# A change to a kernel

A Trainium2 kernel in Tile for eight cores. Each change is traced through the code before it is run; then its result is given, and at the end why.

## The inputs

From the reference program:

~~~python
kernel_name = 'mk_recurrent_d1_jaxref_r8_b679c6'
~~~

The reference program's inputs, by name, type and shape, before any split over the cores:

~~~text
L0_attn_x: bfloat16 [2, 2048, 128]
L0_attn_Wq: bfloat16 [128, 1024]
L0_attn_Wk: bfloat16 [128, 1024]
L0_attn_Wv: bfloat16 [128, 1024]
L0_attn_Wb: bfloat16 [128, 8]
L0_attn_Wa: bfloat16 [128, 8]
L0_attn_Wo: bfloat16 [1024, 128]
L0_attn_ln1_w: bfloat16 [128]
L0_attn_ln1_b: bfloat16 [128]
L0_attn_ln2_w: bfloat16 [128]
L0_attn_ln2_b: bfloat16 [128]
L0_attn_W1: bfloat16 [128, 512]
L0_attn_b1: bfloat16 [512]
L0_attn_W2: bfloat16 [512, 128]
L0_attn_b2: bfloat16 [128]
L0_ffn_gate_weight: bfloat16 [32, 128]
L0_ffn_e_score_correction_bias: bfloat16 [32]
L0_ffn_experts_gate_up: bfloat16 [32, 128, 128]
L0_ffn_experts_down: bfloat16 [32, 128, 64]
L0_ffn_shared_gate_w: bfloat16 [128, 128]
L0_ffn_shared_up_w: bfloat16 [128, 128]
L0_ffn_shared_down_w: bfloat16 [128, 128]
~~~

## The kernel

This version passes the check below. Parts that the changes do not touch are left out, as marked.

~~~python
import contextlib
import heapq
import numpy as np
import ml_dtypes
import concourse.bass as bass
from concourse import mybir
from concourse.libnrt import (
    PhysicalAddress,
    TRN2_NUM_CORES_PER_NODE as NODE,
    get_dma_mask_from_physical,
    logical_to_physical_core_id,
)
from concourse.kernels.custom_comms.operand import DstId, remote_transfer
BF = mybir.dt.bfloat16
F32 = mybir.dt.float32
I32 = mybir.dt.int32
AF = mybir.ActivationFunctionType
ALU = mybir.AluOpType
AX = mybir.AxisListType
GROUPS = [list(range(8))]
SHARD = ("core_b", "hbm")
def input_shard_spec():
# ... lines 23 to 34 left out
def _constants():
    p = np.arange(128)[:, None]
    f = np.arange(128)[None, :]
    ident = (p == f).astype(np.float32)
    upper = (p <= f).astype(np.float32)
    strict = (p > f).astype(np.float32)
    eye32 = (p % 32 == np.arange(32)[None, :]).astype(np.float32)
    near = (p < f) & (p // 8 == f // 8)
    far = (p < f) & (p // 32 == f // 32) & (p // 8 != f // 8)
    diag32 = p // 32 == f // 32
    cols = [ident, upper, strict, np.ones((128, 128)), -1.0 * near, -1.0 * far, diag32, eye32]
    return np.concatenate(cols, 1)
LOG = []
WINDOW, COLUMNS = 2.5, 2800
class Plan:
    LAG = {"PE": 0.16, "ACT": 0.10, "DVE": 0.13, "POOL": 0.13}
    def __init__(self, banks):
        self.now, self.seq = 0.0, 0
        self.heap = []
        self.free = {e: 0.0 for e in self.LAG}
        self.wait = []
        self.res = {"bank": banks}
        self.reswait = []
        self.events = {}
        self.evwait = {}
        self.cols = []
        self.filler = None
    def at(self, t, proc, value=None):
        self.seq += 1
        heapq.heappush(self.heap, (t, self.seq, proc, value))
    def spawn(self, prio, gen):
        self.at(self.now, [prio, gen])
    def fire(self, *names):
        for n in names:
            self.events[n] = self.now
            for p in self.evwait.pop(n, []):
                self.at(self.now, p)
    def fire_at(self, t, name):
        def g():
            self.fire(name)
            return
            yield
        self.at(t, [0, g()])
    def resume(self, proc, value):
        try:
            req = proc[1].send(value)
        except StopIteration:
            return
        self.request(proc, req)
# ... lines 84 to 100 left out
    def count(self, n):
        self.cols.append((self.now, n))
    def quiet(self):
        while self.cols and self.cols[0][0] < self.now - WINDOW:
            self.cols.pop(0)
        return sum(n for _, n in self.cols) < COLUMNS
    def returned(self):
        self.res["bank"] += 1
        return
        yield
    def _again(self, proc, req):
        self.request(proc, req)
        return
        yield
# ... lines 115 to 169 left out
    def _then(self, proc, req):
        self.request(proc, req)
        return
        yield
def on(*choices):
    return ("run", [(choices[i], choices[i + 1]) for i in range(0, len(choices), 2)])
def ev(*names):
    return ("ev", names)
BANK, FREE = ("take", "bank"), ("give", "bank")
def kernel(tc, ins, outs):
    nc = tc.nc
    A = lambda n: ins["L0_attn_" + n]
    Fi = lambda n: ins["L0_ffn_" + n]
    const_np = _constants()
    NCONST = const_np.shape[1]
    ctab = nc.inline_tensor(const_np.astype(ml_dtypes.bfloat16), name="ctab")
    comb_dram = nc.dram_tensor("comb_dram", [32, 512], BF)
    rq_dram = nc.dram_tensor("rq_dram", [64, 128], BF)
    with (
        tc.tile_pool(name="sb", bufs=1) as sb,
        tc.tile_pool(name="wk", bufs=2) as wk,
        tc.tile_pool(name="ps", bufs=8, space=bass.MemoryType.PSUM) as ps,
        contextlib.ExitStack() as stack,
    ):
        def bank(dt=F32):
            return ps.tile([128, 512 if dt is F32 else 1024], dt, name="bank", tag="bank")
        def ibank(dt=F32):
            return bank(dt)
        def acc(tag=""):
            return bank()
        slots = [sb.tile([128, 4, 128], BF, name=f"slots{g}") for g in range(4)]
        ev0 = sb.tile([128, 8, 384], BF, name="ev0")
        ev1 = sb.tile([128, 8, 128], BF, name="ev1")
        moe = sb.tile([128, 8, 768], BF, name="moe")
        cc = stack.enter_context(
            tc.collective(replica_groups=GROUPS, shared_outs=[s[:] for s in slots] + [ev0[:], ev1[:], moe[:]], sems=7))
        pid = nc.sync.partition_id()
        gu_sb = sb.tile([128, 2, 2, 128], BF, name="gu_sb")
        guv = Fi("experts_gate_up").rearrange("(p e) (s i) h -> e i p s h", e=2, s=2)
        dn_sb = sb.tile([128, 4, 64], BF, name="dn_sb")
        x_sb = sb.tile([128, 16, 128], BF, name="x_sb")
# ... lines 211 to 213 left out
        cst = sb.tile([128, NCONST], BF, name="cst")
        nc.scalar.dma_start(cst[:], ctab[:, :])
        rows = sb.tile([8, 128], BF, name="rows")
# ... lines 217 to 219 left out
        wk_sb = sb.tile([128, 256], BF, name="wk_sb")
        wq_sb = sb.tile([128, 256], BF, name="wq_sb")
        wv_sb = sb.tile([128, 256], BF, name="wv_sb")
        wba = sb.tile([128, 4], BF, name="wba")
        wo_sb = sb.tile([128, 2, 128], BF, name="wo_sb")
        nc.sync.dma_start(wk_sb[:], A("Wk")[:, :])
        nc.sync.dma_start(wba[:, 0:2], A("Wa")[:, :])
        nc.sync.dma_start(wba[:, 2:4], A("Wb")[:, :])
        nc.sync.dma_start(wq_sb[:], A("Wq")[:, :])
        nc.sync.dma_start(wv_sb[:], A("Wv")[:, :])
        nc.sync.dma_start(wo_sb[:], A("Wo").rearrange("(h v) d -> v h d", v=128))
        x_own = sb.tile([128, 4, 128], BF, name="x_own")
        nc.sync.dma_start(x_own[:].unsqueeze(2), A("x")[0].rearrange("(g j p) d -> p g j d", j=4, p=128)[:, :, bass.ds(pid & 3, 1), :])
        gw_sb = sb.tile([32, 128], BF, name="gw_sb")
        nc.sync.dma_start(gw_sb[:], Fi("gate_weight")[:, :])
        ebias = sb.tile([128, 32], BF, name="ebias")
        nc.sync.dma_start(ebias[:], Fi("e_score_correction_bias").rearrange("(o e) -> o e", o=1).to_broadcast([128, 32]))
        sg_sb = sb.tile([128, 3, 128], BF, name="sg_sb")
# ... lines 238 to 244 left out
        w1_sb = sb.tile([128, 512], BF, name="w1_sb")
        w2_sb = sb.tile([128, 4, 128], BF, name="w2_sb")
        b2_sb = sb.tile([1, 128], BF, name="b2_sb")
# ... lines 248 to 260 left out
        pl = Plan(8)
        pl.res.update(ktok=2, inv=3, sg=4, hm=3, ut=3)
        def mm(out, lhsT, rhs, **kw):
            pl.count(out.free_size() * lhsT.partition_size() / 128)
            nc.tensor.matmul(out, lhsT, rhs, **kw)
        def tr(out, in_, idn):
            pl.count(out.free_size() * in_.partition_size() / 128)
            nc.tensor.transpose(out, in_, idn)
        def filler():
            mm(bank()[:], ident, cst[:, 0:512], start=True, stop=True)
        def warm():
            yield ev("dma.cst")
            pl.filler = filler
            yield ev("gelu33")
            pl.filler = None
        def copy(eng, dst, src):
            if eng == "ACT":
                nc.scalar.copy(dst, src)
            else:
                nc.vector.tensor_copy(dst, src)
        def us(g, h=None):
            return slice(8 * g, 8 * g + 8) if h is None else slice(8 * g + 4 * h, 8 * g + 4 * h + 4)
        def units(g, h):
            return list(enumerate(range(8 * g + 4 * h, 8 * g + 4 * h + 4)))
        def v4(t):
            return t[:].rearrange("p (u t) -> p u t", u=4)
        def u8(t):
            return t.rearrange("p (h j) -> p h j", h=8)
        def bc(t, g, n=128):
            return t[:, 8 * g : 8 * g + 8].unsqueeze(2).to_broadcast([128, 8, n])
        def rsqrt(v, n, name, out):
            t = sb.tile([128, n], I32, name=name)
            a = sb.tile([128, n], F32, name=name + "a")
            yield on("DVE", 0.1)
            nc.vector.tensor_scalar(t[:], v.bitcast(I32), 1, None, op0=ALU.logical_shift_right)
            yield on("DVE", 0.1)
            nc.vector.tensor_scalar(t[:], t[:], -1, 0x5F3759DF, op0=ALU.mult, op1=ALU.add)
            y = t[:].bitcast(F32)
            for _ in range(2):
                yield on("DVE", 0.1)
                nc.vector.scalar_tensor_tensor(a[:], y, -0.5, y, op0=ALU.mult, op1=ALU.mult)
                yield on("DVE", 0.1)
                nc.vector.tensor_tensor(a[:], a[:], v, op=ALU.mult)
                yield on("DVE", 0.1)
                nc.vector.scalar_tensor_tensor(y, a[:], 1.5, y, op0=ALU.add, op1=ALU.mult)
            out.append(y)
        PHASES = [
            ("natural_log_exp_and_others", []),
            ("silu_and_others", ["ln.done"]),
            ("natural_log_exp_and_others", [f"k.act{g}{h}" for g in range(4) for h in range(2)]),
            ("silu_and_others", [f"D{g}{h}" for g in range(4) for h in range(2)] + ["G.act"]),
            ("gelu_and_others", ["moe.act"]),
        ]
        def phases():
            for i, (name, needs) in enumerate(PHASES):
                yield ev(*needs)
                yield on("ACT", 1.28)
                nc.scalar.preload_act_table_set(name)
                pl.fire(f"P{i}")
        vecf = sb.tile([128, 8], F32, name="vecf")
        TF = [sb.tile([128, 8, 128], BF, name=f"TF{g}") for g in range(4)]
        st = sb.tile([128, 20, 6], F32, name="st")
        lnw = sb.tile([128, 3, 20], F32, name="lnw")
        z = x_sb
        nT = sb.tile([128, 2048], BF, name="nT", tag="nt_gg")
        vt = sb.tile([128, 20], F32, name="vt")
        rs = sb.tile([128, 16], F32, name="rs")
        nmr = sb.tile([128, 16], F32, name="nmr")
        kT = sb.tile([128, 32, 128], BF, name="kT")
        qT = sb.tile([128, 32, 128], BF, name="qT")
        vT = sb.tile([128, 32, 128], BF, name="vT")
        sqk = sb.tile([128, 32, 128], BF, name="sqk")
        sqq = sb.tile([128, 32, 128], BF, name="sqq")
        gz = sb.tile([128, 16, 4], F32, name="gz")
        Lx = sb.tile([128, 4, 32], F32, name="Lx")
        Gx = sb.tile([128, 4, 32], F32, name="Gx")
        GC, ksc, nrm = Gx[:, 1, :], Gx[:, 2, :], Gx[:, 3, :]
        nG = sb.tile([128, 32], F32, name="nG")
        la = sb.tile([128, 4, 2, 4], BF, name="la")
        laf = la[:].rearrange("p g h c -> p (g h c)")
        lsb = sb.tile([128, 4, 2, 4], F32, name="lsb")
        ls32 = sb.tile([128, 32], F32, name="ls32")
        ga = sb.tile([128, 64], F32, name="ga")
        gl = sb.tile([128, 64], F32, name="gl")
        ls = sb.tile([128, 64], F32, name="ls")
        gzf = gz[:].rearrange("p c g -> p (c g)")
        laM = sb.tile([128, 32, 128], BF, name="laM")
        lss = sb.tile([128, 64], F32, name="lss")
        lnc = sb.tile([128, 32], F32, name="lnc")
        lnb = sb.tile([128, 2, 32], BF, name="lnb")
        lnT = sb.tile([64, 128], BF, name="lnT")
        RQ = sb.tile([128, 2, 32, 128], BF, name="RQ")
        AT = sb.tile([128, 32, 128], BF, name="AT")
        PT = sb.tile([128, 32, 128], BF, name="PT")
        Rk = sb.tile([128, 32, 128], BF, name="Rk")
        ktil = sb.tile([128, 32, 128], BF, name="ktil")
        VV, GCI, GQ, WnT = vT, laM, sqq, sqk
        rq = sb.tile([128, 64], BF, name="rq")
        rqT = sb.tile([64, 128], BF, name="rqT")
        xn = sb.tile([128, 4, 128], F32, name="xn")
        ident32 = sb.tile([128, 128], F32, name="ident32")
        xnT32 = sb.tile([128, 512], F32, name="xnT32")
        xnT = sb.tile([128, 512], BF, name="xnT")
        gwT = sb.tile([128, 32], F32, name="gwT")
        shT = sb.tile([128, 3, 128], BF, name="shT")
        sc = sb.tile([128, 4, 32], F32, name="sc")
        def layer_norm():
            for c in range(16):
                yield ev(f"dma.x{c // 4}")
                yield on("DVE", 0.2)
                nc.vector.bn_stats(st[:, c, :], x_sb[:, c, :])
            s = slice(0, 16)
            yield on("DVE", 0.3)
            nc.vector.tensor_tensor(lnw[:, 0, s], st[:, s, 1], st[:, s, 4], op=ALU.add)
            nc.vector.tensor_tensor(lnw[:, 1, s], st[:, s, 1], st[:, s, 4], op=ALU.subtract)
            nc.vector.tensor_tensor(lnw[:, 2, s], st[:, s, 2], st[:, s, 5], op=ALU.add)
            yield on("DVE", 0.1)
            nc.vector.scalar_tensor_tensor(lnw[:, 1, s], lnw[:, 1, s], 32.0, lnw[:, 1, s], op0=ALU.mult, op1=ALU.mult)
            yield on("DVE", 0.1)
            nc.vector.tensor_tensor(lnw[:, 2, s], lnw[:, 1, s], lnw[:, 2, s], op=ALU.add)
            yield on("DVE", 0.1)
            nc.vector.tensor_scalar(vt[:, s], lnw[:, 2, s], (1.0 + 1e-5) / 128.0, 1e-10, op0=ALU.mult, op1=ALU.add)
            yield ev("P0")
            yield on("ACT", 0.12)
            nc.scalar.activation(rs[:], vt[:, s], AF.Ln)
            yield on("ACT", 0.12)
            nc.scalar.activation(rs[:], rs[:], AF.Exp, scale=-0.5)
            pl.fire("ln.done")
            yield on("DVE", 0.1)
            nc.vector.scalar_tensor_tensor(nmr[:], lnw[:, 0, s], -0.5, rs[:], op0=ALU.mult, op1=ALU.mult)
            for c in range(16):
                pl.spawn(2 + 0.1 * (c // 4), normalise(c))
            for g in range(4):
                pl.spawn(2 + 0.1 * g, transpose_n(g))
        def normalise(c):
            eng = yield on("DVE", 0.225, "POOL", 0.36)
            e = nc.gpsimd if eng == "POOL" else nc.vector
            e.tensor_scalar(z[:, c, :], x_sb[:, c, :], rs[:, c : c + 1], nmr[:, c : c + 1], op0=ALU.mult, op1=ALU.add)
            yield ("ev", ())
            pl.fire(f"z{c}")
        def transpose_n(g):
            yield ev(*[f"z{c}" for c in range(4 * g, 4 * g + 4)])
            yield BANK
            zp = bank(BF)
            yield on("PE", 0.26)
            for i in range(4):
                tr(zp[:, 128 * i : 128 * i + 128], z[:, 4 * g + i, :], ident)
            eng = yield on("ACT", 0.62, "DVE", 0.6)
            d = nT[:, 512 * g : 512 * g + 512]
            if eng == "ACT":
                nc.scalar.activation(d, zp[:, 0:512], AF.Identity, scale=vecf[:, 0:1], bias=vecf[:, 1:2])
            else:
                nc.vector.tensor_scalar(d, zp[:, 0:512], vecf[:, 0:1], vecf[:, 1:2], op0=ALU.mult, op1=ALU.add)
            yield FREE
            pl.fire(f"nT{g}")
        def vectors():
            yield ev("dma.rows")
            yield BANK
            vp = bank(BF)
            yield on("PE", 0.05)
            tr(vp[:, 0:8], rows[:], ident[0:8, 0:8])
            yield on("DVE", 0.1)
            nc.vector.tensor_copy(vecf[:], vp[:, 0:8])
            yield FREE
        def project(nm, w, dst, g, h, phase, sq=None):
            yield ev(f"nT{g}", phase)
            yield BANK
            pt = bank()
            yield on("PE", 0.26)
            mm(pt[:], w[:, 128 * h : 128 * h + 128], nT[:, 512 * g : 512 * g + 512], start=True, stop=True)
            yield on("ACT", 0.48)
            nc.scalar.activation(dst[:, us(g, h), :].rearrange("p u t -> p (u t)"), pt[:], AF.Silu)
            yield FREE
            pl.fire(f"{nm}.act{g}{h}")
            if sq is not None:
                eng = yield (on("DVE", 0.34) if nm == "k" or h == 0 else on("POOL", 1.11))
                (nc.gpsimd if eng == "POOL" else nc.vector).tensor_tensor(sq[:, us(g, h), :], dst[:, us(g, h), :], dst[:, us(g, h), :], op=ALU.mult)
                yield ("ev", ())
                pl.fire(f"{nm}.sq{g}{h}")
        def gates():
            yield ev(*[f"nT{g}" for g in range(4)])
            yield BANK
            gp = bank()
            yield on("PE", 0.5)
            for c in range(16):
                mm(gp[:, 4 * c : 4 * c + 4], nT[:, 128 * c : 128 * c + 128], wba[:], start=True, stop=True)
            yield on("DVE", 0.13)
            nc.vector.tensor_copy(gzf, gp[:, 0:64])
            yield FREE
            yield on("ACT", 0.15)
            nc.scalar.activation(ga[:], gzf, AF.Abs)
            yield ev("P2")
            yield on("ACT", 0.15)
            nc.scalar.activation(ga[:], ga[:], AF.Exp, scale=-1.0)
            yield on("ACT", 0.15)
            nc.scalar.activation(gl[:], ga[:], AF.Ln, bias=1.0)
            yield on("DVE", 0.13)
            nc.vector.scalar_tensor_tensor(ls[:], gzf, 0.0, gl[:], op0=ALU.min, op1=ALU.subtract)
            lsv = ls[:].rearrange("p (g c k h) -> p k h g c", g=4, c=4, k=2, h=2)
            yield on("DVE", 0.4)
            for h in range(2):
                nc.vector.tensor_copy(la[:, :, h, :], lsv[:, 0, h])
            for h in range(2):
                nc.vector.tensor_copy(lsb[:, :, h, :], lsv[:, 1, h])
            yield on("DVE", 0.1)
            nc.vector.tensor_copy(ls32[:], laf)
            yield ("ev", ())
            pl.fire("la")
            for g in range(4):
                pl.spawn(4 + g, decay_rows(g))
            yield BANK
            lp = bank()
            yield on("PE", 0.1)
            mm(lp[:, 0:32], upper, laf, start=True, stop=True)
# ... lines 475 to 479 left out
        def decay_rows(g):
            if g % 2 == 0:
                for h in range(2):
                    yield on("DVE", 0.66)
                    for _, u in units(g, h):
                        nc.vector.tensor_scalar(laM[:, u, :], strict, ls32[:, u : u + 1], None, op0=ALU.mult)
                    yield ("ev", ())
                    pl.fire(f"laM{g}{h}")
            else:
                yield on("POOL", 1.9)
                nc.gpsimd.tensor_tensor(
                    laM[:, us(g)], laf[:, us(g)].unsqueeze(2).to_broadcast([128, 8, 128]),
                    strict.unsqueeze(1).to_broadcast([128, 8, 128]), op=ALU.mult)
                yield ("ev", ())
                pl.fire(f"laM{g}0", f"laM{g}1")
        def key_norms():
            yield ev(*[f"k.sq{g}{h}" for g in range(4) for h in range(2)])
            yield BANK
            sp = bank()
            yield on("PE", 0.95)
            for u in range(32):
                mm(sp[:, u : u + 1], sqk[:, u, :], ones[:, 0:1], start=True, stop=True)
            yield on("DVE", 0.1)
            nc.vector.tensor_scalar(lss[:, 0:32], sp[:, 0:32], 1e-6, None, op0=ALU.add)
            yield FREE
            yield ev("P2")
            yield on("ACT", 0.13)
            nc.scalar.activation(lss[:, 0:32], lss[:, 0:32], AF.Ln)
            yield ev("la")
            yield on("DVE", 0.1)
            nc.vector.tensor_tensor(lnc[:], lsb[:].rearrange("p g h c -> p (g h c)"), lss[:, 0:32], op=ALU.subtract)
            yield on("DVE", 0.1)
            nc.vector.tensor_copy(lnb[:, 0, :], lnc[:])
            yield on("DVE", 0.1)
            nc.vector.tensor_tensor(lnb[:, 1, :], lnc[:], lnb[:, 0, :], op=ALU.subtract)
            yield BANK
            tp = bank(BF)
            yield on("PE", 0.06)
            tr(tp[0:64, 0:128], lnb[:].rearrange("p a u -> p (a u)"), ident)
            yield on("DVE", 0.2)
            nc.vector.tensor_copy(lnT[:], tp[0:64, 0:128])
            yield FREE
            pl.fire("lnT")
            yield ev("L")
            yield on("DVE", 0.2)
            nc.vector.tensor_tensor(Lx[:, 2, :], Lx[:, 1, :], Lx[:, 0, :], op=ALU.subtract)
            nc.vector.tensor_scalar(Lx[:, 3, :], lss[:, 0:32], 0.5, None, op0=ALU.mult)
            yield on("DVE", 0.1)
            nc.vector.tensor_tensor(Lx[:, 2, :], Lx[:, 2, :], lnc[:], op=ALU.add)
            yield on("ACT", 0.2)
            nc.scalar.activation(Gx[:], Lx[:], AF.Exp)
            pl.fire("G.act")
            yield on("DVE", 0.1)
# ... lines 533 to 535 left out
        def query_norms():
# ... lines 537 to 540 left out
            for u in range(32):
                mm(sp[:, u : u + 1], sqq[:, u, :], ones[:, 0:1], start=True, stop=True)
            yield on("DVE", 0.1)
            nc.vector.tensor_scalar(lss[:, 32:64], sp[:, 0:32], 1e-6, None, op0=ALU.add)
            yield FREE
            box = []
            yield from rsqrt(lss[:, 32:64], 32, "rqf", box)
            yield on("DVE", 0.2)
            nc.vector.tensor_copy(rq[:, 0:32], box[0])
            nc.vector.tensor_tensor(rq[:, 32:64], box[0], Gx[:, 0, :], op=ALU.mult)
            yield BANK
            tp = bank(BF)
            yield on("PE", 0.06)
            tr(tp[0:64, 0:128], rq[:], ident)
            yield on("DVE", 0.2)
            nc.vector.tensor_copy(rqT[:], tp[0:64, 0:128])
            yield FREE
            nc.sync.dma_start(rq_dram[:, :], rqT[:])
            for g in range(4):
                nc.sync.dma_start(
                    RQ[:, :, us(g), :],
                    rq_dram[:, :].rearrange("(a u) t -> a u t", a=2)[:, us(g), :].unsqueeze(0).to_broadcast([128, 2, 8, 128]))
                pl.fire_at(pl.now + 5.8 + 1.6 * g, f"RQ{g}")
        def decay(g, h):
            yield ev(f"laM{g}{h}", "lnT", "P2")
            yield BANK
            pd = bank()
            yield on("PE", 0.5)
            u0 = 8 * g + 4 * h
            mm(v4(pd), lnT[:], eye32[0:64, u0 : u0 + 4].unsqueeze(2).to_broadcast([64, 4, 128]), start=True, stop=False)
            for i, u in units(g, h):
                mm(pd[:, 128 * i : 128 * i + 128], laM[:, u, :], upper, start=False, stop=i == 3)
            yield on("ACT", 0.48)
            nc.scalar.activation(PT[:, us(g, h), :], v4(pd), AF.Exp)
            yield FREE
            pl.fire(f"D{g}{h}")
        def gram(g, h):
            yield ev(f"k.act{g}{h}", f"laM{g}{h}", "lnT")
            yield BANK
            pg = bank()
            yield on("PE", 0.27)
            for i, u in units(g, h):
                mm(pg[:, 128 * i : 128 * i + 128], kT[:, u, :], kT[:, u, :], start=True, stop=True)
            yield ev(f"D{g}{h}")
            yield on("DVE", 0.6)
            nc.vector.tensor_tensor(AT[:, us(g, h), :], v4(pg), PT[:, us(g, h), :], op=ALU.mult)
            yield FREE
            pl.fire(f"AT{g}{h}")
            yield on("POOL", 1.1)
            nc.gpsimd.tensor_tensor(PT[:, us(g, h), :], PT[:, us(g, h), :], upper4, op=ALU.mult)
            yield ("ev", ())
            pl.fire(f"DM{g}{h}")
        def keys(g):
            yield ev("G", f"k.act{g}0", f"k.act{g}1")
            yield ("take", "ktok")
            yield BANK
            tp = bank(BF)
            yield on("PE", 0.55)
            for i in range(8):
                tr(tp[:, 128 * i : 128 * i + 128], kT[:, 8 * g + i, :], ident)
            ktok = wk.tile([128, 8, 128], BF, name="ktok", tag="ktok")
            eng = yield on("ACT", 0.9, "DVE", 1.13)
            copy(eng, ktok[:].rearrange("p u k -> p (u k)"), tp[:])
            yield FREE
            yield on("POOL", 1.9)
            nc.gpsimd.tensor_tensor(Rk[:, us(g), :], ktok[:], bc(nG, g), op=ALU.mult)
            yield ("ev", ())
            pl.fire(f"Rk{g}")
            yield on("POOL", 1.9)
            nc.gpsimd.tensor_tensor(ktil[:, us(g), :], ktok[:], bc(ksc, g), op=ALU.mult)
            yield ("give", "ktok")
            pl.fire(f"kt{g}")
        def carry(g):
            yield ev("G", f"D{g}0", f"D{g}1")
            yield on("POOL", 1.9)
            nc.gpsimd.tensor_tensor(GCI[:, us(g), :], bc(GC, g), ident.unsqueeze(1).to_broadcast([128, 8, 128]), op=ALU.mult)
            yield ("ev", ())
            pl.fire(f"gc{g}")
        def values(g, h):
            yield ev("G", f"v.act{g}{h}")
            yield BANK
            pv = bank()
            yield on("PE", 0.27)
            for i, u in units(g, h):
                mm(pv[:, 128 * i : 128 * i + 128], vT[:, u, :], wo_sb[:, h, :], start=True, stop=True)
            eng = yield on("ACT", 1.0, "DVE", 0.6)
            if eng == "ACT":
                for i, u in units(g, h):
                    nc.scalar.activation(VV[:, u, :], pv[:, 128 * i : 128 * i + 128], AF.Copy, scale=nrm[:, u : u + 1])
            else:
                u0 = 8 * g + 4 * h
                nc.vector.tensor_tensor(VV[:, us(g, h), :], v4(pv), nrm[:, u0 : u0 + 4].unsqueeze(2).to_broadcast([128, 4, 128]), op=ALU.mult)
            yield FREE
            pl.fire(f"V{g}{h}")
        def queries(g):
            yield ev(f"RQ{g}")
            yield on("DVE", 0.6)
            nc.vector.tensor_tensor(GQ[:, us(g), :], qT[:, us(g), :], RQ[:, 1, us(g), :], op=ALU.mult)
            yield on("DVE", 0.6)
            nc.vector.tensor_tensor(qT[:, us(g), :], qT[:, us(g), :], RQ[:, 0, us(g), :], op=ALU.mult)
            yield ("ev", ())
            pl.fire(f"GQ{g}")
            for h in range(2):
# ... lines 644 to 646 left out
                for i, u in units(g, h):
                    mm(pp[:, 128 * i : 128 * i + 128], kT[:, u, :], qT[:, u, :], start=True, stop=True)
                yield ev(f"DM{g}{h}")
                yield on("DVE", 0.6)
# ... lines 651 to 653 left out
        def inverse(g):
            F = TF[g]
            N64 = F[0:64, :, 64:128]
            yield ("take", "inv")
            Ao = wk.tile([128, 8, 128], BF, name="Ao", tag="Ao", bufs=3)
# ... lines 659 to 665 left out
            X = None
            for k in range(1, 12):
                half = pp[:, 256 * (k % 2) : 256 * (k % 2) + 256]
                hv = u8(half)
                if k <= 7:
# ... lines 671 to 674 left out
                    X = wk.tile([128, 8, 32], BF, name="X", tag="X", bufs=6)
                    eng = yield on("ACT", 0.264, "DVE", 0.335)
                    copy(eng, X[:], hv)
                elif k == 8:
                    G8 = wk.tile([128, 8, 32], BF, name="G8", tag="G8", bufs=3)
# ... lines 680 to 689 left out
                    X = G8
                else:
# ... lines 692 to 695 left out
                    if k < 11:
                        X = wk.tile([128, 8, 32], BF, name="X", tag="X", bufs=6)
                        eng = yield on("ACT", 0.264, "DVE", 0.335)
                        copy(eng, X[:], hv)
                    else:
                        T = wk.tile([128, 2, 8, 32], BF, name="T", tag="T", bufs=3)
# ... lines 702 to 710 left out
            Y = wk.tile([128, 8, 32], BF, name="Y6", tag="Y6", bufs=3)
# ... lines 712 to 718 left out
            if eng == "ACT":
                nc.scalar.activation(Y[:], u8(pp[:, 0:256]), AF.Copy, scale=-1.0)
            else:
                nc.vector.tensor_scalar(Y[:], u8(pp[:, 0:256]), -1.0, None, op0=ALU.mult)
# ... lines 723 to 736 left out
            Y2 = wk.tile([128, 8, 64], BF, name="Y7", tag="Y7")
# ... lines 738 to 741 left out
            if eng == "ACT":
                nc.scalar.activation(Y2[hi, :, :], u8(pq[hi, :]), AF.Copy, scale=-1.0)
            else:
                nc.vector.tensor_scalar(Y2[hi, :, :], u8(pq[hi, :]), -1.0, None, op0=ALU.mult)
# ... lines 746 to 756 left out
        def far(g, Ao):
            for h in range(2):
                eng = yield on("DVE", 0.34, "POOL", 1.1)
                (nc.gpsimd if eng == "POOL" else nc.vector).tensor_tensor(Ao[:, 4 * h : 4 * h + 4, :], AT[:, us(g, h), :], far8.unsqueeze(1).to_broadcast([128, 4, 128]), op=ALU.mult)
            yield ("ev", ())
            pl.fire(f"far{g}")
        def place(g, T, q):
            r = slice(32 * q, 32 * q + 32)
            yield on("POOL", 0.34)
            nc.gpsimd.tensor_copy(TF[g][r, :, r], T[r, 1, :, :])
            if q < 2:
                yield on("POOL", 0.34)
                nc.gpsimd.tensor_copy(TF[g][r, :, 64 + 32 * q : 96 + 32 * q], T[r, 0, :, :])
            yield ("ev", ())
            pl.fire(f"place{g}{q}")
# ... lines 772 to 784 left out
        def wn(g, h):
            yield ev(f"Rk{g}")
            yield BANK
            pw = bank()
            yield on("PE", 0.27)
            for i, u in units(g, h):
                mm(pw[:, 128 * i : 128 * i + 128], Rk[:, u, :], TF[g][:, 4 * h + i, :], start=True, stop=True)
            eng = yield on("ACT", 0.48, "DVE", 0.6)
            copy(eng, WnT[:, us(g, h), :], v4(pw))
            yield FREE
            pl.fire(f"W{g}{h}")
        ys_all = x_sb
        last = {}
        def recurrence():
            S = None
            for g in range(4):
                yield BANK
                py = bank()
                for c in range(4):
                    pair = [8 * g + c, 8 * g + 4 + c]
                    yield ev(f"F{g}", f"V{g}0", f"V{g}1")
                    yield BANK
                    pt = bank()
                    yield on("PE", 0.13)
                    for h, u in enumerate(pair):
                        o = pt[:, 128 * h : 128 * h + 128]
                        mm(o, TF[g][:, u - 8 * g, :], VV[:, u, :], start=h == 0, stop=S is None and h == 1, skip_group_check=True)
                    yield ev(f"W{g}0", f"W{g}1", *([f"S{4 * g + c}"] if S is not None else []))
                    if S is not None:
                        yield on("PE", 0.13)
                        for h, u in enumerate(pair):
                            mm(pt[:, 128 * h : 128 * h + 128], WnT[:, u, :], S[:, h, :], start=False, stop=h == 1, skip_group_check=True)
                    yield ("take", "ut")
                    ut = wk.tile([128, 2, 128], BF, name="ut", tag="ut", bufs=3)
                    eng = yield on("ACT", 0.264, "DVE", 0.335)
                    copy(eng, ut[:], pt[:, 0:256].rearrange("p (h d) -> p h d", h=2))
                    Sn = None
                    if not (g == 3 and c == 3):
                        yield ev(f"kt{g}", f"gc{g}")
                        pt2 = pt
                        yield on("PE", 0.26)
                        for h, u in enumerate(pair):
                            o = pt2[:, 256 + 128 * h : 384 + 128 * h]
                            if S is not None:
                                mm(o, GCI[:, u, :], S[:, h, :], start=True, stop=False)
                            mm(o, ktil[:, u, :], ut[:, h, :], start=S is None, stop=True)
                        Sn = wk.tile([128, 2, 128], BF, name="S", tag="S", bufs=4)
                        pl.spawn(1, state(Sn, pt2, 4 * g + c + 1))
                    else:
                        yield FREE
                    pl.spawn(5, output(g, c, py, pair, S, ut))
                    S = Sn
        def state(Sn, pt, n):
            eng = yield on("ACT", 0.264, "DVE", 0.335)
            copy(eng, Sn[:], pt[:, 256:512].rearrange("p (h d) -> p h d", h=2))
            yield FREE
            pl.fire(f"S{n}")
        def output(g, c, py, pair, S, ut):
            yield ev(f"GQ{g}", f"PT{g}0", f"PT{g}1")
            yield on("PE", 0.26)
            o = py[:, 128 * c : 128 * c + 128]
            if S is not None:
                for h, u in enumerate(pair):
                    mm(o, GQ[:, u, :], S[:, h, :], start=h == 0, stop=False)
            for h, u in enumerate(pair):
                mm(o, PT[:, u, :], ut[:, h, :], start=S is None and h == 0, stop=h == 1)
            yield ("give", "ut")
            if c == 3:
                pl.spawn(3, send(g, py))
        def transfer(arm, dst_rank, src, dst, sem, part):
            lg = arm.logical
            ph = logical_to_physical_core_id(lg - lg % 8 + dst_rank, arm.node_id_4 & 1, trn_type="TRN2")
            pa = PhysicalAddress.from_phys(ph)
            mask = get_dma_mask_from_physical(arm.pa.phys, ph)
            assert mask == 0xFFFF
            return remote_transfer(dst_ids=[DstId(rid=pa.rid, pnc=pa.pnc)], dma_engine_mask=0xF << (4 * part), remote_sem=sem.sem, src=src, dst=dst)
        def send(g, py):
# ... lines 862 to 865 left out
            yield FREE
            yield on("POOL", 0.8)
            for arm in tc.SwitchCoreId([mybir.EngineType.Pool], n=4 * NODE):
                r = arm.logical % 8
# ... lines 870 to 874 left out
        def own_tokens():
# ... lines 876 to 880 left out
            yield on("DVE", 0.3)
            nc.vector.tensor_tensor(lnw[:, 0, s], st[:, s, 1], st[:, s, 4], op=ALU.add)
            nc.vector.tensor_tensor(lnw[:, 1, s], st[:, s, 1], st[:, s, 4], op=ALU.subtract)
            nc.vector.tensor_tensor(lnw[:, 2, s], st[:, s, 2], st[:, s, 5], op=ALU.add)
            yield on("DVE", 0.1)
            nc.vector.scalar_tensor_tensor(lnw[:, 1, s], lnw[:, 1, s], 32.0, lnw[:, 1, s], op0=ALU.mult, op1=ALU.mult)
            yield on("DVE", 0.1)
            nc.vector.tensor_tensor(lnw[:, 2, s], lnw[:, 1, s], lnw[:, 2, s], op=ALU.add)
            yield on("DVE", 0.1)
            nc.vector.tensor_scalar(vt[:, s], lnw[:, 2, s], 1.0 / 128.0, 1e-5, op0=ALU.mult, op1=ALU.add)
            box = []
            yield from rsqrt(vt[:, s], 4, "rso", box)
            ro = box[0]
            nmo = sb.tile([128, 4], F32, name="nmo")
            yield on("DVE", 0.1)
            nc.vector.scalar_tensor_tensor(nmo[:], lnw[:, 0, s], -0.5, ro, op0=ALU.mult, op1=ALU.mult)
            for c in range(4):
                eng = yield on("DVE", 0.25, "POOL", 0.36)
                e = nc.gpsimd if eng == "POOL" else nc.vector
                e.tensor_scalar(xn[:, c, :], x_own[:, c, :], ro[:, c : c + 1], nmo[:, c : c + 1], op0=ALU.mult, op1=ALU.add)
            yield on("DVE", 0.1)
            nc.vector.tensor_copy(ident32[:], ident)
# ... lines 903 to 909 left out
            yield FREE
            yield on("POOL", 0.6)
            nc.gpsimd.tensor_copy(xnT[:], xnT32[:])
            yield ("ev", ())
            pl.fire("xnT")
            yield ev("dma.sg")
            yield BANK
            tp = bank(BF)
            yield on("PE", 0.3)
            for k in range(3):
                tr(tp[:, 128 * k : 128 * k + 128], sg_sb[:, k, :], ident)
            tr(tp[:, 384:416], gw_sb[:], ident[0:32, 0:32])
            yield on("DVE", 0.45)
            nc.vector.tensor_copy(shT[:].rearrange("p a h -> p (a h)"), tp[:, 0:384])
            yield on("DVE", 0.1)
            nc.vector.tensor_copy(gwT[:], tp[:, 384:416])
            yield FREE
            pl.fire("shT")
            yield BANK
            lg = bank()
            yield on("PE", 0.5)
            for c in range(4):
                mm(lg[:, 32 * c : 32 * c + 32], xnT32[:, 128 * c : 128 * c + 128], gwT[:], start=True, stop=True)
            yield ev("P3")
            yield on("ACT", 0.16)
            nc.scalar.activation(sc[:].rearrange("p c e -> p (c e)"), lg[:, 0:128], AF.Tanh, scale=0.5)
            yield FREE
            yield from router()
        def router():
            def op(cost=0.2):
                return on("DVE", cost)
            yield op()
            nc.vector.tensor_scalar(sc[:], sc[:], 0.5, 0.5, op0=ALU.mult, op1=ALU.add)
            sfc = sb.tile([128, 4, 32], F32, name="sfc")
            yield op()
            nc.vector.tensor_tensor(sfc[:], sc[:], ebias[:].unsqueeze(1).to_broadcast([128, 4, 32]), op=ALU.add)
            gs = sb.tile([128, 4, 8], F32, name="gs")
            yield op()
            nc.vector.tensor_reduce(gs[:].rearrange("p c g -> p (c g)"), sfc[:].rearrange("p c (g s) -> p (c g) s", s=4), axis=AX.X, op=ALU.max)
            m8 = sb.tile([128, 4, 8], F32, name="m8")
            gr = sb.tile([128, 4, 8], F32, name="gr")
            yield op(0.4)
            for c in range(4):
                nc.vector.max(m8[:, c, :], gs[:, c, :])
            yield op(0.06)
            nc.vector.memset(m8[:, :, 4:8], 3.0e38)
# ... lines 956 to 960 left out
            mk = sb.tile([128, 4, 32], F32, name="mk")
# ... lines 962 to 970 left out
            sel = sb.tile([128, 4, 32], F32, name="sel")
# ... lines 972 to 978 left out
            tsum = sb.tile([128, 4], F32, name="tsum")
            yield op()
            nc.vector.tensor_reduce(tsum[:], sel[:], axis=AX.X, op=ALU.add)
            yield op(0.1)
            nc.vector.tensor_scalar(tsum[:], tsum[:], 1e-20, None, op0=ALU.add)
            yield op(0.1)
            nc.vector.reciprocal(tsum[:], tsum[:])
            yield op(0.1)
            nc.vector.tensor_scalar(tsum[:], tsum[:], 2.5, None, op0=ALU.mult)
            comb = sb.tile([128, 4, 32], BF, name="comb")
# ... lines 989 to 995 left out
            combT = sb.tile([32, 512], BF, name="combT")
# ... lines 997 to 1010 left out
        def expert_weights():
# ... lines 1012 to 1019 left out
            mine = sb.tile([128, 768], BF, name="mine")
            yield on("ACT", 0.7)
            nc.scalar.copy(mine[:], tp[:, 0:768])
            yield FREE
            yield on("POOL", 0.5)
            inc = cc.remote_dma_broadcast_einops(moe[:], mine[:], remote_sem=cc.sems[6], repeat="R p f -> S p R f")
            cc.wait_inc(cc.sems[6], inc, acquire=[moe[:]])
            pl.fire_at(pl.now + 8.0, "moe.w")
        gtok = sb.tile([128, 4, 128], F32, name="gtok")
        cB0 = sb.tile([128, 8, 512], BF, name="cB0")
        def cBv(p):
            if p < 8:
                return cB0[:, p, :]
            return RQ[:].rearrange("p a u t -> p (a u t)")[:, 512 * (p - 8) : 512 * (p - 8) + 512]
        def expert(p, gacc, first, final):
            o = 256 * (p % 2)
            wg = moe[:, p // 2, o : o + 128] if p < 16 else shT[:, 0, :]
            wu = moe[:, p // 2, o + 128 : o + 256] if p < 16 else shT[:, 1, :]
            wd = moe[:, p // 2, 512 + 128 * (p % 2) : 640 + 128 * (p % 2)] if p < 16 else shT[:, 2, :]
            yield ("take", "sg")
            yield BANK
            pg = bank()
            yield on("PE", 0.26)
            mm(pg[:], wg, xnT[:], start=True, stop=True)
            sg = wk.tile([128, 512], BF, name="sgt", tag="sgt", bufs=4)
            yield on("ACT", 0.48)
            nc.scalar.activation(sg[:], pg[:], AF.Silu)
            yield FREE
            yield BANK
            pu = bank()
            yield on("PE", 0.26)
            mm(pu[:], wu, xnT[:], start=True, stop=True)
            if p < 16:
                eng = yield on("POOL", 1.11, "DVE", 0.34)
                e = nc.gpsimd if eng == "POOL" else nc.vector
                e.tensor_tensor(sg[:], sg[:], cBv(p), op=ALU.mult)
            yield ("take", "hm")
            hm = wk.tile([128, 512], BF, name="hm", tag="hm", bufs=3)
            yield on("DVE", 0.6)
            nc.vector.tensor_tensor(hm[:], pu[:], sg[:], op=ALU.mult)
            yield FREE
            yield ("give", "sg")
            yield on("PE", 0.26)
            for c in range(4):
                mm(
                    gacc[:, 128 * c : 128 * c + 128], hm[:, 128 * c : 128 * c + 128], wd,
                    start=first and c == 0, stop=final and c == 3, skip_group_check=True)
            yield ("give", "hm")
            pl.fire(f"ex{p}")
        def experts():
            yield ev("xnT", "shT", "moe.w", "P3")
            yield BANK
            gacc = bank()
            order = [16] + list(range(16))
            for n, p in enumerate(order):
                if p < 16:
                    yield ev("cB0" if p < 8 else "cB1")
                if n >= 4:
                    yield ev(f"ex{order[n - 4]}")
                if n == 16:
                    yield ev(*[f"ex{q}" for q in order[:-1]])
                pl.spawn(27, expert(p, gacc, n == 0, n == 16))
            yield ev(f"ex{order[-1]}")
            yield on("ACT", 0.48)
            nc.scalar.activation(gtok[:].rearrange("p c d -> p (c d)"), gacc[:], AF.Silu)
            yield FREE
            pl.fire("moe.act", "gtok")
        late = {}
        res = sb.tile([128, 4, 128], BF, name="res")
        z2 = sb.tile([128, 4, 128], BF, name="z2")
        hT = sb.tile([128, 512], BF, name="hT")
        st2 = sb.tile([128, 4, 6], F32, name="st2")
        mv2 = sb.tile([128, 4, 2], F32, name="mv2")
        vt2 = sb.tile([128, 4], F32, name="vt2")
        x1 = xnT32[:].rearrange("p (g d) -> p g d", g=4)
        late["gg"] = None
        def residual(g):
            yield ev(f"slots{g}", "xnT")
            yield BANK
            pt = bank()
# ... lines 1100 to 1102 left out
            yield on("DVE", 0.2)
            nc.vector.tensor_tensor(x1[:, g, :], pt[:, 0:128], xn[:, g, :], op=ALU.add)
            yield FREE
            yield on("DVE", 0.2)
# ... lines 1107 to 1114 left out
            yield on("DVE", 0.2)
            nc.vector.tensor_tensor(xn[:, g, :], xn[:, g, :], x_own[:, g, :], op=ALU.add)
            yield ("ev", ())
            pl.fire(f"base{g}")
        def tail(g0, g1, evt, sem):
            n = g1 - g0
            gr = range(g0, g1)
            yield ev(*[f"x1{g}" for g in gr])
            yield on("DVE", 0.1)
            nc.vector.tensor_scalar(vt2[:, g0:g1], mv2[:, g0:g1, 1], 1e-5, None, op0=ALU.add)
            box = []
            yield from rsqrt(vt2[:, g0:g1], n, f"rf{g0}", box)
            r = box[0]
            yield on("DVE", 0.25 * n)
            for g in gr:
                nc.vector.tensor_scalar(z2[:, g, :], x1[:, g, :], mv2[:, g, 0:1], r[:, g - g0 : g - g0 + 1], op0=ALU.subtract, op1=ALU.mult)
            yield BANK
            tp = bank(BF)
            yield on("PE", 0.07 * n)
            for g in gr:
                tr(tp[:, 128 * (g - g0) : 128 * (g - g0) + 128], z2[:, g, :], ident)
            hs = hT[:, 128 * g0 : 128 * g1]
            yield on("DVE", 0.12 + 0.13 * n)
            nc.vector.tensor_scalar(hs, tp[:, 0 : 128 * n], vecf[:, 2:3], vecf[:, 3:4], op0=ALU.mult, op1=ALU.add)
            yield FREE
            yield ev("P4", *[f"nT{g}" for g in range(4)])
            if late["gg"] is None:
                late["gg"] = sb.tile([128, 4, 512], BF, name="gg", tag="nt_gg")
            gg = late["gg"]
            yield BANK
            po = bank()
            yield on("PE", 0.02 + 0.06 * n)
            mm(po[:, 0 : 128 * n].rearrange("p (c d) -> p c d", c=n), ones[0:1, :], b2_sb[:].unsqueeze(1).to_broadcast([1, n, 128]), start=True, stop=False)
            for f in range(4):
                pl.spawn(3 if g0 else 48, up(f, g0, g1, hs, gg))
            for f in range(4):
                yield ev(f"gelu{g0}{f}")
                yield on("PE", 0.066 * n)
                for g in gr:
                    mm(po[:, 128 * (g - g0) : 128 * (g - g0) + 128], gg[:, f, 128 * g : 128 * g + 128], w2_sb[:, f, :], start=False, stop=f == 3 and g == g1 - 1)
            yield ev("gtok", *[f"base{g}" for g in gr])
            yield on("DVE", 0.07 + 0.13 * n)
            nc.vector.tensor_tensor(x1[:, g0:g1], po[:, 0 : 128 * n].rearrange("p (c d) -> p c d", c=n), gtok[:, g0:g1, :], op=ALU.mult)
            yield FREE
            yield on("DVE", 0.07 + 0.13 * n)
            nc.vector.tensor_tensor(res[:, g0:g1, :], x1[:, g0:g1], xn[:, g0:g1, :], op=ALU.add)
            yield ev(*(["out0"] if g0 else []))
            yield on("POOL", 0.5)
            inc = cc.remote_dma_broadcast_einops(evt[:], res[:, g0:g1, :].rearrange("p c d -> p (c d)"), remote_sem=sem, repeat="R p f -> S p R f")
            cc.wait_inc(sem, inc, acquire=[evt[:]])
# ... lines 1165 to 1170 left out
        def up(f, g0, g1, hs, gg):
            n = 128 * (g1 - g0)
            yield BANK
            pt = bank()
            yield on("PE", 0.02 + 0.06 * (g1 - g0))
            mm(pt[:, 0:n], w1_sb[:, 128 * f : 128 * f + 128], hs, start=True, stop=True)
            yield on("ACT", 0.15 + 0.11 * (g1 - g0))
            nc.scalar.activation(gg[:, f, 128 * g0 : 128 * g1], pt[:, 0:n], AF.Gelu, bias=vecf[:, 4 + f : 5 + f])
            yield FREE
            pl.fire(f"gelu{g0}{f}")
        for g in range(4):
            pl.fire_at((2.7, 4.1, 4.9, 5.7)[g], f"dma.x{g}")
        pl.fire_at(4.0, "dma.cst")
        pl.spawn(0, warm())
        pl.fire_at(7.0, "dma.rows")
        pl.fire_at(11.5, "dma.own")
        pl.fire_at(13.0, "dma.sg")
        pl.fire_at(14.5, "dma.gu")
        pl.spawn(0, phases())
        pl.spawn(1, layer_norm())
        pl.spawn(1, vectors())
        pl.spawn(3, gates())
        pl.spawn(3, key_norms())
        pl.spawn(12, query_norms())
        pl.spawn(0.5, recurrence())
        for g in range(4):
            for h in range(2):
                pl.spawn(3 + 0.1 * g, project("k", wk_sb, kT, g, h, "P1", sqk))
                pl.spawn(5 + 0.1 * g, decay(g, h))
                pl.spawn(5 + 0.1 * g, gram(g, h))
                pl.spawn(11 + g, project("q", wq_sb, qT, g, h, "P3", sqq))
                pl.spawn(12 + g, project("v", wv_sb, vT, g, h, "P3"))
                pl.spawn(10 + 10 * g, values(g, h))
            pl.spawn(10 + 10 * g, keys(g))
            pl.spawn(14 + 10 * g, carry(g))
            pl.spawn(10 + 10 * g, queries(g))
            pl.spawn(8 + 10 * g, inverse(g))
        pl.spawn(13, own_tokens())
        pl.spawn(2.5, expert_weights())
        pl.spawn(27, experts())
        for g in range(4):
            pl.spawn(2 if g == 3 else 30, residual(g))
        pl.spawn(48, tail(0, 3, ev0, cc.sems[4]))
        pl.spawn(2, tail(3, 4, ev1, cc.sems[5]))
        pl.run()
        print("planned", pl.now, {k: round(v, 1) for k, v in pl.events.items() if not k.startswith(("z", "dma", "place"))})
~~~

## The check

Each version is built for the chip and then run in the instruction-level simulator with its race detector on. The run must end, and the outputs must be finite and agree with the reference within bounds. A version can fail by a data race, a semaphore race, a deadlock, NaN or inf, wrong values, a read of memory that it has not written, or a refusal by the build. The simulator fills memory that was never written with NaN and refuses most reads of bytes that still belong to an earlier tile. Tile gives a tile its slot at its first write; tiles of one tag take their slots in the order in which the code first writes them, while other ready work may be reordered; a deadlock over slots is found when the kernel is built. The race detector takes semaphore waits and drains, with what follows from them, as order. Queue order serves between TensorE's matmuls and transposes, except in the row-tile case below; on another engine it does not order a compute instruction's write after an earlier compute instruction's read, whatever the distance. It also counts as data races, when nothing orders them, two engines on one PSUM bank and 32-partition quadrant, reads included; two matmuls from different row tiles of one tiling mode into one bank and quadrant; and two Pool instructions in which different Q7 cores both read or both write the same 16 partitions, the cores being counted from each operand's start partition. A wait on an engine's compute instruction covers its earlier compute instructions. Most reads of SBUF or PSUM bytes last written under another tensor's name are refused, padding included.

## Change 1, to the kernel above

~~~diff
--- before.py
+++ after.py
@@ -289,24 +289,13 @@
         def bc(t, g, n=128):
             return t[:, 8 * g : 8 * g + 8].unsqueeze(2).to_broadcast([128, 8, n])
         def rsqrt(v, n, name, out):
-            t = sb.tile([128, n], I32, name=name)
-            a = sb.tile([128, n], F32, name=name + "a")
-            yield on("DVE", 0.1)
-            nc.vector.tensor_scalar(t[:], v.bitcast(I32), 1, None, op0=ALU.logical_shift_right)
-            yield on("DVE", 0.1)
-            nc.vector.tensor_scalar(t[:], t[:], -1, 0x5F3759DF, op0=ALU.mult, op1=ALU.add)
-            y = t[:].bitcast(F32)
-            for _ in range(2):
-                yield on("DVE", 0.1)
-                nc.vector.scalar_tensor_tensor(a[:], y, -0.5, y, op0=ALU.mult, op1=ALU.mult)
-                yield on("DVE", 0.1)
-                nc.vector.tensor_tensor(a[:], a[:], v, op=ALU.mult)
-                yield on("DVE", 0.1)
-                nc.vector.scalar_tensor_tensor(y, a[:], 1.5, y, op0=ALU.add, op1=ALU.mult)
+            y = sb.tile([128, n], F32, name=name)[:]
+            yield on("POOL", 0.3)
+            nc.gpsimd.tensor_scalar(y, v, -0.5, None, op0=ALU.pow)
+            yield ("ev", ())
             out.append(y)
         PHASES = [
-            ("natural_log_exp_and_others", []),
-            ("silu_and_others", ["ln.done"]),
+            ("silu_and_others", []),
             ("natural_log_exp_and_others", [f"k.act{g}{h}" for g in range(4) for h in range(2)]),
             ("silu_and_others", [f"D{g}{h}" for g in range(4) for h in range(2)] + ["G.act"]),
             ("gelu_and_others", ["moe.act"]),
@@ -380,11 +369,9 @@
             nc.vector.tensor_tensor(lnw[:, 2, s], lnw[:, 1, s], lnw[:, 2, s], op=ALU.add)
             yield on("DVE", 0.1)
             nc.vector.tensor_scalar(vt[:, s], lnw[:, 2, s], (1.0 + 1e-5) / 128.0, 1e-10, op0=ALU.mult, op1=ALU.add)
-            yield ev("P0")
-            yield on("ACT", 0.12)
-            nc.scalar.activation(rs[:], vt[:, s], AF.Ln)
-            yield on("ACT", 0.12)
-            nc.scalar.activation(rs[:], rs[:], AF.Exp, scale=-0.5)
+            yield on("POOL", 0.3)
+            nc.gpsimd.tensor_scalar(rs[:], vt[:, s], -0.5, None, op0=ALU.pow)
+            yield ("ev", ())
             pl.fire("ln.done")
             yield on("DVE", 0.1)
             nc.vector.scalar_tensor_tensor(nmr[:], lnw[:, 0, s], -0.5, rs[:], op0=ALU.mult, op1=ALU.mult)
@@ -449,7 +436,7 @@
             yield FREE
             yield on("ACT", 0.15)
             nc.scalar.activation(ga[:], gzf, AF.Abs)
-            yield ev("P2")
+            yield ev("P1")
             yield on("ACT", 0.15)
             nc.scalar.activation(ga[:], ga[:], AF.Exp, scale=-1.0)
             yield on("ACT", 0.15)
@@ -502,7 +489,7 @@
             yield on("DVE", 0.1)
             nc.vector.tensor_scalar(lss[:, 0:32], sp[:, 0:32], 1e-6, None, op0=ALU.add)
             yield FREE
-            yield ev("P2")
+            yield ev("P1")
             yield on("ACT", 0.13)
             nc.scalar.activation(lss[:, 0:32], lss[:, 0:32], AF.Ln)
             yield ev("la")
@@ -562,7 +549,7 @@
                     rq_dram[:, :].rearrange("(a u) t -> a u t", a=2)[:, us(g), :].unsqueeze(0).to_broadcast([128, 2, 8, 128]))
                 pl.fire_at(pl.now + 5.8 + 1.6 * g, f"RQ{g}")
         def decay(g, h):
-            yield ev(f"laM{g}{h}", "lnT", "P2")
+            yield ev(f"laM{g}{h}", "lnT", "P1")
             yield BANK
             pd = bank()
             yield on("PE", 0.5)
@@ -930,7 +917,7 @@
             yield on("PE", 0.5)
             for c in range(4):
                 mm(lg[:, 32 * c : 32 * c + 32], xnT32[:, 128 * c : 128 * c + 128], gwT[:], start=True, stop=True)
-            yield ev("P3")
+            yield ev("P2")
             yield on("ACT", 0.16)
             nc.scalar.activation(sc[:].rearrange("p c e -> p (c e)"), lg[:, 0:128], AF.Tanh, scale=0.5)
             yield FREE
@@ -1067,7 +1054,7 @@
             yield ("give", "hm")
             pl.fire(f"ex{p}")
         def experts():
-            yield ev("xnT", "shT", "moe.w", "P3")
+            yield ev("xnT", "shT", "moe.w", "P2")
             yield BANK
             gacc = bank()
             order = [16] + list(range(16))
@@ -1137,7 +1124,7 @@
             yield on("DVE", 0.12 + 0.13 * n)
             nc.vector.tensor_scalar(hs, tp[:, 0 : 128 * n], vecf[:, 2:3], vecf[:, 3:4], op0=ALU.mult, op1=ALU.add)
             yield FREE
-            yield ev("P4", *[f"nT{g}" for g in range(4)])
+            yield ev("P3", *[f"nT{g}" for g in range(4)])
             if late["gg"] is None:
                 late["gg"] = sb.tile([128, 4, 512], BF, name="gg", tag="nt_gg")
             gg = late["gg"]
@@ -1195,11 +1182,11 @@
         pl.spawn(0.5, recurrence())
         for g in range(4):
             for h in range(2):
-                pl.spawn(3 + 0.1 * g, project("k", wk_sb, kT, g, h, "P1", sqk))
+                pl.spawn(3 + 0.1 * g, project("k", wk_sb, kT, g, h, "P0", sqk))
                 pl.spawn(5 + 0.1 * g, decay(g, h))
                 pl.spawn(5 + 0.1 * g, gram(g, h))
-                pl.spawn(11 + g, project("q", wq_sb, qT, g, h, "P3", sqq))
-                pl.spawn(12 + g, project("v", wv_sb, vT, g, h, "P3"))
+                pl.spawn(11 + g, project("q", wq_sb, qT, g, h, "P2", sqq))
+                pl.spawn(12 + g, project("v", wv_sb, vT, g, h, "P2"))
                 pl.spawn(10 + 10 * g, values(g, h))
             pl.spawn(10 + 10 * g, keys(g))
             pl.spawn(14 + 10 * g, carry(g))
~~~

### Trace

1. The hunks, in order.
   - `rsqrt`: the I32 tile, the scratch `a` and the eight DVE instructions go. One F32 tile `y` under the same name and one Pool `tensor_scalar` with `ALU.pow` replace them.
   - `PHASES`: the leading exp/ln entry goes and silu loses its `ln.done` need. Five entries become four.
   - `layer_norm`: the wait on `P0` and the ACT `Ln` and `Exp` are replaced by a Pool pow from `vt[:, s]` into `rs[:]`.
   - `gates`, `key_norms`, `decay`: `P2` becomes `P1`.
   - `own_tokens`, `experts`: `P3` becomes `P2`. `tail`: `P4` becomes `P3`.
   - The spawns: `project` for k takes `P0` instead of `P1`; q and v take `P2` instead of `P3`.

2. Is the renumbering consistent? `phases()` fires `P{i}` by index. New table: P0 = silu, P1 = natural_log_exp, P2 = silu, P3 = gelu. k projections (Silu) wait on P0. Gates' Exp and Ln, key norms' Ln and decay's Exp wait on P1. Tanh, q and v Silu and the experts' Silu wait on P2. The Gelu stage waits on P3. Every printed consumer names the set it named before. No printed line still waits on `P4`. Parts of `query_norms`, `expert_weights` and `residual` are left out, so nothing is claimed of them.

3. Can the phase chain stall? P0 has no needs, so it fires. P1 needs eight `k.act` events. Each needs `nT{g}` and P0. `nT{g}` needs `z` events, which `normalise` fires, and those are spawned after `nmr` in `layer_norm`. The path to the `z` events now needs only DVE, Pool and the x DMAs. P2 needs the eight `D` events and `G.act`. `D` needs `laM`, `lnT` and P1; `lnT` needs `la`, and `la` needs P1. `G.act` follows `lnT` and `L` in `key_norms`, whose setting lines are left out but do not change. P3 needs `moe.act`, which needs P2 through `experts`. The graph has no cycle. `ln.done` is now fired without a waiter in the table, which is harmless in `fire`.

4. Could an activation run under the wrong set? The Trainium skill's ScalarE page warns that a function missing from the active set gives a wrong result without a fault. Exp and Ln in `gates` come after P1, and both must be emitted before `la`, hence before any `D`, hence before P2 is requested. The key norms' `Ln` precedes `lnT`, and its `Exp` precedes `G.act`. Silu for k precedes P1 through `k.act`. `Abs` in `gates` and `Identity` in `transpose_n` may run under silu; that page lists abs, copy and identity as filler of every set. No Exp or Ln remains before P1, since `layer_norm` dropped both. The removed leading preload therefore has no user left.

5. Is the pow operand legal? `nc.gpsimd.tensor_scalar(y, v, -0.5, None, op0=ALU.pow)`: input and output are F32 SBUF on 128 partitions, with an immediate scalar. The four sources are `lss[:, 32:64]`, `vt[:, s]` in `own_tokens`, `vt2[:, 0:3]` and `vt2[:, 3:4]`; `layer_norm` adds `vt[:, 0:16]`. None is PSUM, which Pool could not touch. The passing code already issues `tensor_scalar` on Pool in `normalise`, with two ops. The pow op itself is new; the Trainium skill does not say which engine accepts it. The Pool is a set of programmable cores, so an elementwise power there is plausible. This remains the main doubt.

6. Are the bases positive, and is the result the same? In `layer_norm` the base is a scaled variance plus 1e-10: `lnw[:, 2]` adds 32·d² to the two M2 terms, all nonnegative. `lss` is a sum of squares plus 1e-6. `own_tokens` adds 1e-5, `tail` adds 1e-5 to `mv2[:, g, 1]`. Every base is above zero, so base^-0.5 is finite. Before, `rsqrt` was a bit guess with two Newton steps; the exact power differs from it by a few parts in a million. The `layer_norm` form exp(-0.5·ln v) is the same function. Values hold.

7. Do the users of `y` accept the new object? Before, `y` was `t[:].bitcast(F32)`, an AP on a tile whose Python name left scope at return. Now it is an AP from `sb.tile(...)[:]`, with the same shape and dtype. `ro[:, c : c + 1]` and `r[:, g - g0 : ...]` slice an F32 AP as pointer scalars; `box[0]` with `Gx[:, 0, :]` is [128, 32] against [128, 32]. The names are `rqf`, `rso`, `rf0`, `rf3`, all distinct, so no slot is shared; and the `a` tiles vanish, so space shrinks.

8. Is anything unordered? `rs` is written by Pool and read by DVE for `nmr`, then by DVE or Pool in `normalise`. The tile framework tracks each access, and the producing instruction stands earlier in the code than every reader. All Pool operands of these accesses start at partition 0 and span 128, so core k handles partitions 16k to 16k+15 in writer and reader alike. The `("ev", ())` after each Pool issue is the planner's existing idiom, used in `normalise` and `carry`, and `yield from` passes it through.

9. Does the changed plan endanger slots? Emission order shifts because costs move from DVE and ACT to Pool. Banks are still taken and given by tokens, and no bank line changes. `S` has four buffers; `ut` has three tokens, given back only in `output` after its reads of `S`, so at most three outputs are pending. `gg` shares `nt_gg` with `nT`: its first write waits on P3, which waits on `moe.act`. The q and v projections have priority 11 to 15 and wait on the same P2 that the experts at 27 wait on, with each expert queueing behind them on PE and ACT. The last reader of `nT` is therefore planned well before. `Y7` has two buffers against three `inv` tokens; its lines are partly left out, and its group priorities are ten apart, so three at once seems remote.

10. Weighing: the renumbering closes, the positive bases close NaN, and tracked dependencies close the race question. The riskiest new access is the Pool write of `rs`, read at once by DVE for `nmr`; `pl.fire("ln.done")` and the `nmr` line come after it in the same generator, so the dependency is recorded. Remaining risk is a refusal of pow on Pool, or a plan shift in unseen lines. The forecast is that the version passes.

Verdict before the run: it passes the check (chance of passing: 87 in 100).

### Result

The version was refused by the build.

~~~text
AssertionError: tensor_scalar on nc.gpsimd: op0=pow and op1=bypass must each be one of bypass, add, subtract, mult, max, min, is_equal, is_gt, is_ge, is_le, is_lt, the Pool engine's TENSOR_SCALAR op set (neuron-cc: NCC_IXCG966 "Instruction engine check failed (Pool)"; a bit-vector op pair is a Vector-engine-only form there, NCC_IBIR766). not_equal and the bit-vector ops run on nc.vector.tensor_scalar; divide, pow, mod and abs_max on neither engine's tensor_scalar
~~~

## Trying a fix

The message refuses op0=pow with op1=bypass: pow is in neither the Pool engine's listed set nor the vector engine's `tensor_scalar`. Change 1 brings pow in at two printed places: `nc.gpsimd.tensor_scalar(y, v, -0.5, None, op0=ALU.pow)` in `rsqrt`, and its twin from `vt[:, s]` into `rs[:]` in `layer_norm`. The message does not say which was built first, and both are illegal. Moving pow to DVE would meet the same refusal. Restoring ACT's `Ln` and `Exp` in `layer_norm` would need the exp/ln set that the change removed. A repair can supply a reciprocal square root from accepted operations without ACT. The former shift, multiply-add and two Newton steps on DVE do so for every caller; `layer_norm` can keep its result in `rs` with `nmr` as scratch.

~~~diff
--- before.py
+++ after.py
@@ -289,9 +289,21 @@
         def bc(t, g, n=128):
             return t[:, 8 * g : 8 * g + 8].unsqueeze(2).to_broadcast([128, 8, n])
-        def rsqrt(v, n, name, out):
-            y = sb.tile([128, n], F32, name=name)[:]
-            yield on("POOL", 0.3)
-            nc.gpsimd.tensor_scalar(y, v, -0.5, None, op0=ALU.pow)
-            yield ("ev", ())
+        def rsqrt(v, n, name, out, t=None, a=None):
+            if t is None:
+                t_tile = sb.tile([128, n], I32, name=name)
+                a_tile = sb.tile([128, n], F32, name=name + "a")
+                t, a = t_tile[:], a_tile[:]
+            yield on("DVE", 0.1)
+            nc.vector.tensor_scalar(t, v.bitcast(I32), 1, None, op0=ALU.logical_shift_right)
+            yield on("DVE", 0.1)
+            nc.vector.tensor_scalar(t, t, -1, 0x5F3759DF, op0=ALU.mult, op1=ALU.add)
+            y = t.bitcast(F32)
+            for _ in range(2):
+                yield on("DVE", 0.1)
+                nc.vector.scalar_tensor_tensor(a, y, -0.5, y, op0=ALU.mult, op1=ALU.mult)
+                yield on("DVE", 0.1)
+                nc.vector.tensor_tensor(a, a, v, op=ALU.mult)
+                yield on("DVE", 0.1)
+                nc.vector.scalar_tensor_tensor(y, a, 1.5, y, op0=ALU.add, op1=ALU.mult)
             out.append(y)
         PHASES = [
@@ -370,7 +382,5 @@
             yield on("DVE", 0.1)
             nc.vector.tensor_scalar(vt[:, s], lnw[:, 2, s], (1.0 + 1e-5) / 128.0, 1e-10, op0=ALU.mult, op1=ALU.add)
-            yield on("POOL", 0.3)
-            nc.gpsimd.tensor_scalar(rs[:], vt[:, s], -0.5, None, op0=ALU.pow)
-            yield ("ev", ())
+            yield from rsqrt(vt[:, s], 16, "rsn", [], rs[:].bitcast(I32), nmr[:])
             pl.fire("ln.done")
             yield on("DVE", 0.1)
~~~

Every pow is gone, and each replacement operation stood in the passing kernel on the same engine. The bases stay positive, and two Newton steps leave only a few parts in a million. `layer_norm` takes no new tile, and its final write of `nmr` follows the scratch use. The table sequence stays at four entries. What remains is a changed emission order, which might uncover a slot deadlock or a stale phase name in an unprinted line; that risk looks moderate. Chance of passing: 83 in 100.

The patched version passed the check.

The run confirms that the build takes the version once both pow lines are gone, and that the values stay within bounds; the patched version was not run on a chip. The patch cures the fault. The shorter table sequence is kept. Given up is the move of the reciprocal square root to Pool: `rsqrt` is again the eight-instruction DVE chain, and `layer_norm` now uses it too. The two hunks were tested together, so neither is proven alone.

## Why change 1 failed

What decides is the operator set of one instruction on one engine, as the build's message lists it: `op0` and `op1` must each belong to that set. Both pow calls give no `op1`, and the message shows it as bypass, which is in the set, so the first operator alone broke the rule. Before the change no printed Pool `tensor_scalar` used anything but `ALU.mult` and `ALU.add`, as in `normalise`, and the square roots came from the DVE chain and from ACT's `Ln` and `Exp`.

On a chip. The build refuses this version, so no program exists and nothing reaches a chip.

The trace in hindsight. Step 5 went wrong. It asked whether the pow operand is legal, checked memory, dtype and partitions, then let the op through because Pool is "a set of programmable cores, so an elementwise power there is plausible". Programmable cores do not imply that an opcode accepts every ALU operator. Its appeal to `normalise` supports mult and add alone. The place to stop was `op0=ALU.pow` in the diff. Step 10 named the refusal as a remaining risk but still chose a pass.

Step 9 is loose on `Y7`: three `inv` tokens against two buffers was closed by "seems remote", not by a line. The patched version leaves that part alone and passed, so no second fault showed there, though its plan is not the one that step 9 weighed. The patched version also has no Pool pow left, so its pass does not test what step 8 says of those accesses.

To carry over. When a change moves a `tensor_scalar` to another engine or gives it a new ALU operator, check each operator against that instruction's own op set on that engine; legal memory, dtype and shape, or another operator already used there, do not settle it.
